# A change to a kernel

A Trainium2 kernel in raw Bass. Each change is traced through the code before it is run; then its result is given, and at the end why.

## The inputs

The reference program's inputs, by name, type and shape:

~~~text
x: float32 [1250, 512]
src: int32 [41250]
dst: int32 [41250]
L0_gnn_W1_rel: float32 [512, 512]
L0_gnn_b1: float32 [512]
L0_gnn_W1_root: float32 [512, 512]
L0_gnn_W2_rel: float32 [512, 512]
L0_gnn_b2: float32 [512]
L0_gnn_W2_root: float32 [512, 512]
L0_ffn_Wr: float32 [512, 8]
L0_ffn_W1: float32 [8, 512, 256]
L0_ffn_b1: float32 [8, 256]
L0_ffn_W2: float32 [8, 256, 512]
L0_ffn_b2: float32 [8, 512]
~~~

## The kernel

This version passes the check below. Parts that the changes do not touch are left out, as marked.

~~~python
import concourse.bass as bass
from concourse import mybir
from contextlib import ExitStack
import itertools
F32, I32, BF16 = mybir.dt.float32, mybir.dt.int32, mybir.dt.bfloat16
ALU, ACT, AX = mybir.AluOpType, mybir.ActivationFunctionType, mybir.AxisListType
P = 128
N, E, D = 1250, 41250, 512
C = D // P
NX, F = 8, 256
FC = F // P
CAP = 512
NQ = -(-N // P)
NS = NQ * P
LIGHT = N - (NQ - 1) * P
SHADOW = P - LIGHT
DROWS = 125
DLEN = E // DROWS
SLOTS = 12
MAXR = 64
FLYING = 3
LW = MAXR + 8
RUN = LW
ZERO = N
TROWS = N + 1 + P
BIG = 3.4028235e38
TOP = 3.3895313892515355e38
EPS = 1e-5
PAIR = 2
SUBS = SLOTS // PAIR
LAP = 2 * SUBS
SPANS = ((0, LIGHT), (P, NS))
SHIFTS = (28, 24, 20, 16, 12, 8, 4, 0)
NEWTON = 3
RSQRT = 4 + 2 * NEWTON
J = P // NX
NC = 10
CN = N // NC
KP = 2
TC = NC * KP
PAIRS = TC // 2
LCAP = 40
LPAD = LCAP + 16
FIXED = 5
MINP = 2 * (FIXED + 1)
NEG = -3e38
PARTS = ((0, 112), (112, CN))
HPARTS = ((0, 1), (1, 2), (2, 4), (4, 6), (6, 8), (8, NC))
HGROUP = [i for i, (lo, hi) in enumerate(HPARTS) for _ in range(lo, hi)]
HEAVY = 3
GROUPS = ((0, 4), (4, 8), (8, NQ))
FIRST = 2
DOWN = 5
class Chain:
    def __init__(self, eng, sem):
        self.eng, self.sem, self.n = eng, sem, 0
    def do(self, ins):
        ins.then_inc(self.sem, 1)
        self.n += 1
        return self.n
    def link(self, ins):
        n = self.do(ins)
        self.eng.wait_ge(self.sem, n)
        return n
def build(nc, x, src, dst, w1_rel, b1, w1_root, w2_rel, b2, w2_root, wr, fw1, fb1, fw2, fb2, out):
    with ExitStack() as ctx:
        def sb(name, shape, dt=F32):
            return ctx.enter_context(nc.sbuf_tensor(name, shape, dt))
        def ps(name, shape, dt=F32):
            return ctx.enter_context(nc.psum_tensor(name, shape, dt))
        def sem(name):
            return ctx.enter_context(nc.semaphore(name))
        def dram(name, shape, dt=F32):
            return nc.dram_tensor(name, shape, dt, kind="Internal").ap()
# ... lines 75 to 80 left out
        ttd = dram("ttd", (NQ, TC * P), BF16)
# ... lines 82 to 87 left out
        idx1 = weights[:, 4 * C * D + NC * 3 * D // 2:4 * C * D + NX * C * F].bitcast(I32)
# ... lines 89 to 107 left out
        ident, ones = sb("ident", [P, P]), sb("ones", [P, P])
        nident, npcol = sb("nident", [P, P], BF16), sb("npcol", [P, 1])
        LT = sb("LT", [P, NS])
        rest_of = LT[:, 0:NQ * LW].rearrange("p (q k) -> p q k", q=NQ)
        left = LT[:, NQ * LW:NQ * (LW + LPAD)].rearrange("p (q k) -> p q k", q=NQ)
        ldiff = weights[:, 8 * C * D:8 * C * D + NQ * LPAD].rearrange("p (q k) -> p q k", q=NQ)
        slots = [sb(f"slots{u}", [P, TC * P // 2]) for u in range(2)]
        sel = [m[:, :].bitcast(BF16).rearrange("p (k m) -> p k m", k=TC) for m in slots]
# ... lines 116 to 137 left out
        stage = weights[:, 12 * C * D - (NC + 2) * D:12 * C * D - 2 * D].rearrange("p (c d) -> p c d", c=NC)
# ... lines 139 to 184 left out
        meta1 = sb("meta1", [1, 2 * NQ + 1], I32)
        both1 = sb("both1", [1, NQ], I32)
        evens, nvalid, base = sb("evens", [NQ, 2], I32), sb("nvalid", [P, NQ]), sb("base", [P, NC])
        fbk, fb2_ = sb("fbk", [P, NQ]), sb("fb2_", [P, NQ])
# ... lines 189 to 191 left out
        over, good, goodi = sb("over", [NQ, 2]), sb("good", [P, 1]), sb("goodi", [1, 1], I32)
# ... lines 193 to 214 left out
        wtok = sb("wtok", [P, NQ, NX])
        prow = ps("prow", [P, 3 * 512])
        pt0, pt1, pg = (prow[:, 512 * i:512 * i + 512] for i in range(3))
        pp = [ps("pp0", [P, 2, 512]), ps("pp1", [P, 2, 512])]
        ph, po = ([pp[i][:, u, :] for u in range(2)] for i in range(2))
        pl = ps("pl", [P, 512])
        names = """x dst small dnx gt gfree gedge gmax edge general w fw fw2 tab src dstf rec recs xs
            ready done fin rT rTe aT aTe gn h sc xin x2 xn nT nTe lg lge xns bn rc ra b2s hc hh hr hm hl nmx exp
            apart_s warm apart_g apart_v out add neg bits bias pairs pa merge mask
            li gr xt xte hb ge ob oe du dg dd dy xo bp wy""".split()
        S = {n: sem("s_" + n) for n in names}
        s_gather = [[sem(f"s_gather{l}_{j}") for j in range(LAP)] for l in range(2)]
        s_ic = [[sem(f"s_ic{l}_{b}") for b in range(2)] for l in range(2)]
        s_sel, s_hot = ([sem(f"{n}{u}") for u in range(2)] for n in ("s_sel", "s_hot"))
        s_rows = [sem(f"s_rows{q}") for q in range(NQ)]
        s_run = [sem(f"s_run{q}") for q in range(NQ)]
        s_hx = [sem(f"s_hx{i}") for i in range(len(HPARTS))]
        s_w1 = [sem(f"s_w1_{e}") for e in range(NX)]
        s_rowsin = [sem(f"s_rowsin{i}") for i in range(3)]
        v, a, t, g, s = nc.vector, nc.scalar, nc.tensor, nc.gpsimd, nc.sync
        cv, ca, ct, cg = (Chain(e, sem(n)) for e, n in ((v, "c_vec"), (a, "c_act"), (t, "c_pe"), (g, "c_pool")))
        def after(eng, chain, n):
            eng.wait_ge(chain.sem, n)
# ... lines 238 to 257 left out
        def select(m, op, base, pat, mult, fill):
            return cg.do(g.affine_select(out=m, in_=m, compare_op=op, fill=fill, base=base, pattern=pat,
                                         channel_multiplier=mult))
# ... lines 261 to 290 left out
        zeros = zrow.bitcast(BF16).unsqueeze(1)
        a.dma_start(hot[CN:CN + 1, :, 0, :], negrow.unsqueeze(1).to_broadcast([1, NC, D])).then_inc(S["neg"], 16)
        a.dma_start(hot[CN:CN + 1, :, 1:3, :].rearrange("p c w d -> p c (w d)"), zeros.to_broadcast([1, NC, 2 * D]))\
            .then_inc(S["neg"], 16)
        for r in range(CN + 1, P):
            a.dma_start(hot[r:r + 1, :, :, :].rearrange("p c w d -> p (c w d)").rearrange("p (i d) -> p i d", d=2 * D),
                        zeros.to_broadcast([1, 3 * NC // 2, 2 * D])).then_inc(S["neg"], 16)
        after(a, cg, n_ident)
        n_nident = ca.do(a.activation(nident[:, :], ident[:, :], ACT.Copy, scale=-1.0))
# ... lines 300 to 309 left out
        HQ = NQ // 2
        xc = x.rearrange("(c p) d -> p c d", p=CN)
        for lo, hi in PARTS:
            s.dma_start(big_x[lo:hi, 0:HQ, :], xc[lo:hi, 0:HQ, :]).then_inc(S["x"], 16)
        s.wait_ge(s_rows[NQ - 1], 16)
        for lo, hi in PARTS:
            s.dma_start(big_x[lo:hi, HQ:NQ, :], xc[lo:hi, HQ:NQ, :]).then_inc(S["x"], 16)
        for i, w in enumerate((w1_rel, w1_root, w2_rel, w2_root)):
            s.dma_start(wraw[:, i, :, :], w.rearrange("(c p) i -> p c i", p=P)).then_inc(S["w"], 16)
# ... lines 319 to 360 left out
        def spread(col, diagf):
            return v.tensor_tensor(diagf.rearrange("p (q k) -> p q k", q=NQ),
                                   ident[:, :].unsqueeze(1).to_broadcast([P, NQ, P]),
                                   col.unsqueeze(2).to_broadcast([P, NQ, P]), ALU.mult)
        def row_on_all(col, diagf):
            after(t, cv, cv.do(spread(col, diagf)))
            return [ct.do(t.matmul(prow[:, i:i + 512], ones[:, :], diagf[:, i:i + 512], start=True, stop=True))
                    if i + 512 <= NS else
                    ct.do(t.matmul(prow[:, i:NS], ones[:, :], diagf[:, i:NS], start=True, stop=True))
                    for i in range(0, NS, 512)]
# ... lines 371 to 412 left out
        for i, first in enumerate((2, 1, 0)):
            s.dma_start(recs[:, 1 + 3 * i:4 + 3 * i, :], ranked[:, first:NQ - 1:3, :]).then_inc(S["recs"], 16)
        s.dma_start(k0i[:, :], recd[N - SHADOW - 1:N - SHADOW, 2:3].to_broadcast([P, 1])).then_inc(S["recs"], 16)
        after(a, cg, n_neg)
        after(a, cv, n_mean)
# ... lines 418 to 423 left out
        for lo, hi in PARTS:
# ... lines 425 to 449 left out
        n_low = {}
        def middle(c):
            b = (pt0, pt1, pg)[c % 3]
            if c >= 3:
                after(t, ca, n_low[c - 3])
            after(t, ca, n_high[c])
            ct.do(t.matmul(b[0:CN, :], ident[0:CN, 0:CN], big_x[0:CN, c, :], start=True, stop=False))
            after(a, ct, ct.do(t.matmul(b[0:CN, :], nident[0:CN, 0:CN], hot[0:CN, c, 0, :], start=False, stop=True)))
            n_mid[c] = ca.do(a.activation(hot[0:CN, c, 1, :], b[0:CN, :], ACT.Copy))
        def low(c):
            b = (pt0, pt1, pg)[c % 3]
            after(t, ca, n_mid[c])
            ct.do(t.matmul(b[0:CN, :], ident[0:CN, 0:CN], big_x[0:CN, c, :], start=True, stop=False))
            ct.do(t.matmul(b[0:CN, :], nident[0:CN, 0:CN], hot[0:CN, c, 0, :], start=False, stop=False))
            after(a, ct, ct.do(t.matmul(b[0:CN, :], nident[0:CN, 0:CN], hot[0:CN, c, 1, :], start=False, stop=True)))
            n_low[c] = ca.do(a.activation(hot[0:CN, c, 2, :], b[0:CN, :], ACT.Copy))
# ... lines 466 to 488 left out
        for q in range(NQ):
            g.indirect_dma_start(runs[:, q, :], None, srcp,
                                 bass.IndirectOffsetOnAxis(starti[:, q:q + 1], 1)).then_inc(s_run[q], 16)
        def input_rows(qs):
            for q in qs:
                g.indirect_dma_start(xs[q], None, x, bass.IndirectOffsetOnAxis(nodei[:, q:q + 1], 0)).then_inc(S["xin"], 16)
        def first_rows(qs):
            for q in qs:
                g.indirect_dma_start(own_row[q], None, tab1,
                                     bass.IndirectOffsetOnAxis(nodei[:, q:q + 1], 0)).then_inc(S["xs"], 16)
        cv.do(v.memset(half3[:, :], 1.5))
        cv.link(v.tensor_scalar(k0s[:, :], shm[:, :], 2.0, -1.0, ALU.mult, ALU.add))
        cv.link(v.tensor_scalar(cap[:, :], k0s[:, :], BIG, None, ALU.mult))
        after(v, cg, n_iota)
        cv.do(v.tensor_copy(pcol[:, :], jji[:, :]))
        n_npcol = cv.do(v.tensor_scalar(npcol[:, :], jji[:, :], -1.0, None, ALU.mult))
        cv.do(v.tensor_scalar(pos[:, :], sdeg[:, :], 0.0, None, ALU.is_gt))
        n_nodei = cv.do(v.tensor_copy(nodei[:, :], node[:, :]))
        after(g, cv, n_nodei)
        input_rows(range(HQ, NQ))
        g.wait_ge(S["tab"], n_tab)
        first_rows(range(HQ, NQ))
        cv.link(v.tensor_tensor(within[:, :, :], kio.unsqueeze(1).to_broadcast([P, NQ, RUN]),
                                scnt[:, :].unsqueeze(2).to_broadcast([P, NQ, RUN]), ALU.is_lt))
        cv.link(v.tensor_copy(nodef[:, :], node[:, :]))
        cv.link(v.tensor_scalar(k0s[:, :], pcol[:, :], float(ZERO + 1), None, ALU.add))
        cv.link(v.tensor_tensor(k0s[:, :], k0s[:, :], nodef[:, 0:1], ALU.subtract))
        cv.link(v.tensor_scalar(k0s[:, :], k0s[:, :], shm[:, :], None, ALU.mult))
        cv.link(v.tensor_tensor(nodef[:, 0:1], nodef[:, 0:1], k0s[:, :], ALU.add))
        n_nodeo = cv.do(v.tensor_copy(nodeo[:, :], nodef[:, :]))
        cv.do(v.memset(left[:, :, :], 0.0))
        for lo, hi in ((0, HQ), (HQ, NQ)):
# ... lines 521 to 575 left out
        def sorted_left(qs):
            n = {q: n_taken for q in qs}
            for it in range(LCAP // 8):
                for q in qs:
                    after(v, cv, n[q])
                    n[q] = cv.do(v.max(out=left[:, q, 8 * it:8 * it + 8], in_=rest_of[:, q, 0:MAXR]))
                if it + 1 < LCAP // 8:
                    for q in qs:
                        after(v, cv, n[q])
                        n[q] = cv.do(v.match_replace(out=rest_of[:, q, :], in_to_replace=left[:, q, 8 * it:8 * it + 8],
                                                     in_values=rest_of[:, q, :], imm_value=0.0))
        def differences(lo, hi):
            after(v, cv, cv.n)
            cv.link(v.tensor_tensor(ldiff[:, lo:hi, :], left[:, lo:hi, :],
                                    fbk[:, lo:hi].unsqueeze(2).to_broadcast([P, hi - lo, LPAD]), ALU.subtract))
            return cv.do(v.scalar_tensor_tensor(ldiff[:, lo:hi, :], left[:, lo:hi, :], 0.0, ldiff[:, lo:hi, :],
                                                ALU.is_gt, ALU.mult))
# ... lines 593 to 606 left out
                                     tloc[:, h * NQ // 2:(h + 1) * NQ // 2, :].rearrange("p q k -> p (q k)"), ident[:, :]))
        low(NC - 1)
        after(a, ct, n_tt)
        n_bits = ca.do(a.activation(tbits[0:NQ * TC // 2, :, :], po[1][0:NQ * TC // 2, 0:2 * P].rearrange("p (h m) -> p h m", h=2),
                                    ACT.Copy))
        after(a, ca, n_bits)
        for h in range(2):
            a.dma_start(ttd.rearrange("(h q) (k m) -> h (q k) m", h=2, m=P)[h, :, :], tbits[0:NQ * TC // 2, h, :])\
                .then_inc(S["bits"], 16)
        after(g, ca, n_low[NC - 1])
        first_rows(range(0, HQ))
        def selectors(q):
            a.dma_start(sel[q % 2].rearrange("p k m -> p (k m)"), ttd[q:q + 1, :].to_broadcast([P, TC * P]))\
                .then_inc(s_sel[q % 2], 16)
        def one_hot(q, u):
            a.wait_ge(s_sel[u], q // 2 * 16 + 16)
            a.activation(sel[u], sel[u], ACT.Abs, bias=npcol[:, :]).then_inc(s_hot[u], 1)
            a.wait_ge(s_hot[u], q // 2 * 2 + 1)
            a.activation(sel[u], sel[u], ACT.Relu, bias=ones[:, 0:1], scale=-1.0).then_inc(s_hot[u], 1)
        a.wait_ge(S["bits"], 32)
        selectors(0)
        cv.link(v.scalar_tensor_tensor(fb2_[:, :], fbk[:, :], float(-ZERO), pos[:, :], ALU.add, ALU.mult))
        cv.link(v.scalar_tensor_tensor(fb2_[:, :], fb2_[:, :], float(ZERO), node[:, :], ALU.add, ALU.subtract))
        cv.link(v.scalar_tensor_tensor(fb2_[:, :], fb2_[:, :], good[:, :], node[:, :], ALU.mult, ALU.add))
        cv.link(v.tensor_scalar(fbk[:, :], fb2_[:, :], 1.0, None, ALU.add))
        after(v, ct, n_starts)
        cv.do(v.tensor_scalar(meta1[:, 0:NQ + 1], pl[0:1, 32:32 + NQ + 1], 0.5, None, ALU.mult))
        n_meta1 = cv.do(v.tensor_scalar(meta1[:, NQ + 1:], pl[0:1, 33 + NQ:33 + 2 * NQ], 0.5, -float(FIXED - 3),
                                        ALU.mult, ALU.add))
        after(v, ct, n_wraw)
        n_lists_first = differences(0, FIRST)
        after(v, cv, n_meta1)
        n_meta = cv.link(v.scalar_tensor_tensor(both1[:, :], meta1[:, 0:NQ], 64.0, meta1[:, NQ + 1:], ALU.mult, ALU.add))
        sorted_left(range(FIRST, NQ))
        n_lists = differences(FIRST, NQ)
        after(a, cv, n_meta1)
        starts1 = [a.value_load(meta1[0:1, q:q + 1], min_val=0, max_val=(NQ - 1) * LCAP // 2) * 2 for q in range(NQ)]
        after(a, cv, n_npcol)
        n_idx1s = {}
        for q in range(NQ):
            if q == 0:
                after(a, cv, n_lists_first)
            if q == FIRST:
                selectors(1)
                one_hot(0, 0)
                after(a, cv, n_lists)
            n_idx1 = n_idx1s[q] = ca.do(a.activation(idx1[:, bass.ds(starts1[q], LPAD)], ldiff[:, q, :], ACT.Identity,
                                        bias=fb2_[:, q:q + 1], scale=good[:, :]))
            after(a, ca, n_idx1)
        one_hot(1, 1)
        after(g, ct, ct.n)
        v.wait_ge(S["tab"], n_tab)
        v.wait_ge(S["src"], 32)
        after(t, cv, n_meta)
        after(t, ca, n_low[NC - 1])
        t.wait_ge(S["neg"], 64)
        t.wait_ge(S["bias"], 48)
        v.sem_inc(S["done"], SUBS)
        g.sem_inc(S["ready"], FLYING)
        tables = (tab1, tab2[0:N + 1, :])
        tabc = tab2[0:N, :].rearrange("(c p) d -> p c d", p=CN)
        for l in range(2):
# ... lines 669 to 673 left out
            def load_indices(i, b):
                s.dma_start(ic[:, b * SLOTS:(b + 1) * SLOTS], idx1[:, bass.ds((i * 2 + b) * SLOTS, SLOTS)])\
                    .then_inc(s_ic[l][b], 16)
# ... lines 677 to 702 left out
            if l:
                for i, (c0, c1) in enumerate(HPARTS):
                    for lo, hi in PARTS:
                        s.dma_start(stage[lo:hi, c0:c1, :], tabc[lo:hi, c0:c1, :]).then_inc(s_hx[i], 16)
            def landed(n, j):
                s.wait_ge(s_gather[l][j], n)
                s.sem_inc(S["ready"], 1)
# ... lines 710 to 717 left out
            n = s.snap(n_pairs_s // LAP * 32 + 32)
            for j in range(LAP - 1):
                with s.If(n_pairs_s % LAP > j):
                    landed(n, j)
            with s.Fori(0, 1):
                s.sem_inc(S["apart_s"], 1)
            g.wait_ge(S["general"], l + 1)
            if l == 0:
                after(g, ca, n_idx1s[FIRST - 1])
                n_pairs = g.value_load(meta1[0:1, NQ:NQ + 1], min_val=NQ * MINP // 2, max_val=NQ * LCAP // 2)
            base_g = n_pairs if l else 0
            def gathers(i, j):
                b, h = j // SUBS, j % SUBS
                g.wait_ge(S["done"], base_g + i * LAP + (j + 1))
                g.sem_inc(S["apart_g"], 1)
                g.wait_ge(S["ready"], base_g + i * LAP + (j + 1))
                g.sem_inc(S["apart_g"], 1)
                if h == 0:
                    g.wait_ge(s_ic[l][b], i * 16 + 16)
                    g.sem_inc(S["apart_g"], 1)
                for k in range(PAIR):
                    g.indirect_dma_start(ring[:, h * PAIR + k, :], None, tables[l],
                                         bass.IndirectOffsetOnAxis(ic[:, j * PAIR + k:j * PAIR + k + 1], 0))\
                        .then_inc(s_gather[l][j], 16)
# ... lines 742 to 745 left out
                with g.If(n_pairs % LAP > j):
                    gathers(n_pairs // LAP, j)
            with g.Fori(0, 1):
                g.sem_inc(S["apart_g"], 1)
            if l == 0:
                for q in range(NQ):
                    g.wait_ge(S["hc"], q + 1)
                    g.indirect_dma_start(tab2, bass.IndirectOffsetOnAxis(nodeo[:, q:q + 1], 0), stage[:, q, :], None)\
                        .then_inc(S["sc"], 16)
                    if q == NQ - 2:
                        input_rows(range(0, HQ))
            good_v = v.value_load(goodi[0:1, 0:1], min_val=0, max_val=1)
            with v.If(good_v == 0):
                if l == 0:
                    v.wait_ge(S["bits"], 32)
                    after(v, ca, n_idx1)
                v.wait_ge(S["gt"], 32 * l + 16)
                v.memset(maxima, -BIG).then_inc(S["gmax"], 1)
                v.wait_ge(S["gmax"], 3 * l + 1)
# ... lines 765 to 782 left out
            def pe_pair(k, j):
                v.wait_ge(S["pairs"], k * PAIRS + (j + 1))
                v.wait_ge(S["pa"], k * PAIRS + j)
                v.tensor_tensor(acc[:, :, :], acc[:, :, :], pp[j % 2][:, :, :], ALU.max).then_inc(S["pa"], 1)
            def in_ring(slot):
                return ring.rearrange("p (h a) d -> p h a d", a=2)[:, bass.ds(slot % SUBS, 1), :, :]\
                    .rearrange("p h a d -> p (h a) d")
            def pool_pair(slot):
                v.wait_ge(S["ready"], first_pair + slot + (FLYING + 1))
                v.wait_ge(S["done"], first_pair + slot + SUBS)
                v.tensor_tensor(accg, accg, in_ring(slot), ALU.max).then_inc(S["done"], 1)
            def first_three(k, lo):
                v.wait_ge(S["ready"], first_pair + lo + (FLYING + 1))
                v.wait_ge(S["pairs"], k * PAIRS + 1)
                v.tensor_tensor(acc[:, :, :], in_ring(lo), pp[0][:, :, :], ALU.max).then_inc(S["pa"], 1)
                v.wait_ge(S["pa"], k * PAIRS + 1)
                v.sem_inc(S["apart_v"], 1)
                if k % NQ == HEAVY:
                    v.wait_ge(S["ready"], first_pair + lo + (FLYING + 2))
                    v.wait_ge(S["done"], first_pair + lo + SUBS)
                    v.scalar_tensor_tensor(accg, carry[:, :].unsqueeze(1).to_broadcast([P, 2, D]), cap[:, :],
                                           in_ring(lo + 1), ALU.min, ALU.max).then_inc(S["done"], 2)
                    pool_pair(lo + 2)
                else:
                    v.wait_ge(S["ready"], first_pair + lo + (FLYING + 3))
                    v.wait_ge(S["done"], first_pair + lo + SUBS)
                    v.tensor_tensor(accg, in_ring(lo + 1), in_ring(lo + 2), ALU.max).then_inc(S["done"], 3)
            def clamp(q):
                v.wait_ge(S["h"], q + 1)
                v.tensor_scalar(stage[:, q, :], own_row[q], TOP, None, ALU.min).then_inc(S["hc"], 1)
            def rest(c):
                v.wait_ge(S["hh"], c + 1)
                v.tensor_tensor(stage[0:CN, c, :], stage[0:CN, c, :], hot[0:CN, c, 0, :], ALU.subtract).then_inc(S["hr"], 1)
            def lowest(c):
                v.wait_ge(S["hm"], c + 1)
                v.tensor_tensor(hot[0:CN, c, 2, :], stage[0:CN, c, :], hot[0:CN, c, 1, :], ALU.subtract).then_inc(S["hl"], 1)
            def add_and_moments(q):
                v.wait_ge(S["gn"], NQ + q + 1)
                v.scalar_tensor_tensor(xs[q], pg, 0.0, xs[q], ALU.max, ALU.add).then_inc(S["x2"], 1)
                v.wait_ge(S["x2"], q + 1)
                v.bn_stats(st2[:, :], xs[q]).then_inc(S["bn"], 1)
                v.wait_ge(S["bn"], 2 * q + 1)
                v.sem_inc(S["apart_v"], 1)
                if q:
                    v.wait_ge(S["xn"], q)
                v.bn_aggr(mv2[:, :], st2[:, :]).then_inc(S["bn"], 1)
            def guess(q):
                v.wait_ge(S["bn"], 2 * q + 2)
                v.sem_inc(S["apart_v"], 1)
                for i, ins in enumerate(itertools.islice(rsqrt_steps(rs2, mv2[:, 1:2], rva, rvb), 4)):
                    ins.then_inc(S["rc"], 1)
                    v.wait_ge(S["rc"], 4 * q + i + 1)
            def normalize(q):
                v.wait_ge(S["bn"], 2 * q + 2)
                v.sem_inc(S["apart_v"], 1)
                done = 0
                for ins in rsqrt_steps(rs2, mv2[:, 1:2], rva, rvb):
                    ins.then_inc(S["rc"], 1)
                    done += 1
                    v.wait_ge(S["rc"], 4 * q + done)
                v.wait_ge(S["nT"], q)
                v.wait_ge(S["xns"], 16 * q)
                v.tensor_scalar(xin[:, :], xs[q], mv2[:, 0:1], rs2[:, 0:1], ALU.subtract, ALU.mult)\
                    .then_inc(S["xn"], 1)
            def merge(k):
# ... lines 848 to 850 left out
                if l:
                    v.scalar_tensor_tensor(acc[:, :, :], accg, BIG, acc[:, :, :], ALU.min, ALU.max).then_inc(S["merge"], 1)
                else:
                    v.tensor_tensor(acc[:, :, :], acc[:, :, :], accg, ALU.max).then_inc(S["merge"], 1)
                v.wait_ge(S["merge"], NQ + 2 * q + 1 if l else q + 1)
                if k:
                    v.wait_ge(S["aT"], k)
                if l == 0:
                    v.tensor_tensor(agg[:, :], acc[:, 0, :], acc[:, 1, :], ALU.max).then_inc(S["fin"], 1)
                    if q == 0:
                        v.wait_ge(S["fin"], 1)
                        cv.link(v.tensor_copy(carry[:, :], agg[:, :]))
                else:
                    v.tensor_tensor(acc[:, 0, :], acc[:, 0, :], acc[:, 1, :], ALU.max).then_inc(S["merge"], 1)
                    v.wait_ge(S["merge"], NQ + 2 * q + 2)
                    v.scalar_tensor_tensor(agg[:, :], acc[:, 0, :], TOP, acc[:, 0, :], ALU.is_lt, ALU.mult)\
# ... lines 867 to 869 left out
            def vec_tile(k):
                q = k % NQ
                both = v.value_load(both1[0:1, q:q + 1], min_val=MINP // 2 - 2, max_val=NQ * LCAP // 2 * 64)
                lo, m = both // 64, both % 64
                if k:
                    v.wait_ge(S["fin"], k)
                    v.sem_inc(S["apart_v"], 1)
                if k == NQ:
                    rest(0)
                    rest(1)
                    lowest(0)
                    rest(2)
                    lowest(1)
                    rest(3)
                    lowest(2)
                    first_three(k, lo)
                    for j in range(1, PAIRS):
                        if j + 3 < NC:
                            rest(j + 3)
                        if j + 2 < NC:
                            lowest(j + 2)
                        pe_pair(k, j)
                        if j == 6:
                            with v.Fori(3, m) as i:
                                pool_pair(lo + i)
                        if j == 7:
                            pool_pair(lo + m)
                        if j == 8:
                            pool_pair(lo + m + 1)
                else:
                    first_three(k, lo)
                    pe_pair(k, 1)
                    pe_pair(k, 2)
                    if l:
                        add_and_moments(q - 1)
                        pe_pair(k, 3)
                        guess(q - 1)
                    else:
                        pe_pair(k, 3)
                    pe_pair(k, 4)
                    if l == 0 and q:
                        clamp(q - 1)
                    pe_pair(k, 5)
                    with v.Fori(3, m) as i:
                        pool_pair(lo + i)
                    pe_pair(k, 6)
                    pe_pair(k, 7)
                    pool_pair(lo + m)
                    pe_pair(k, 8)
                    pool_pair(lo + m + 1)
                    pe_pair(k, 9)
                v.wait_ge(S["done"], first_pair + lo + m + (SUBS + 2))
                v.sem_inc(S["apart_v"], 1)
                merge(k)
            if l:
                v.wait_ge(S["fin"], NQ)
                v.wait_ge(S["gn"], NQ)
                cv.link(v.tensor_scalar(key[:, :], node[:, :], -1.0 / 4096, 2047.0 / 4096, ALU.mult, ALU.add))
                n_diag = cv.do(spread(key[:, :], iddiag))
                cv.do(v.tensor_copy(vals[:, :, :, 0], pcol[:, :].unsqueeze(1).to_broadcast([P, NQ, NX])))
                cv.do(v.tensor_copy(vals[:, :, :, 1], qcol[:, :].unsqueeze(2).to_broadcast([P, NQ, NX])))
                cv.do(v.tensor_scalar(nhi, nodei[:, :], 5, None, ALU.logical_shift_right))
                cv.link(v.tensor_scalar(nlo, nodei[:, :], 31, None, ALU.bitwise_and))
                cv.do(v.tensor_copy(vals[:, :, :, 2], nhi.unsqueeze(2).to_broadcast([P, NQ, NX])))
                cv.do(v.tensor_copy(vals[:, :, :, 3], nlo.unsqueeze(2).to_broadcast([P, NQ, NX])))
                v.wait_ge(S["xin"], 16 * NQ)
            for q in range(NQ):
                vec_tile(l * NQ + q)
            if l == 0:
                clamp(NQ - 1)
            else:
                cv.link(v.tensor_scalar(j15[:, :], jji[:, :], J - 1, None, ALU.bitwise_and))
                cv.do(v.tensor_copy(jf[:, :], j15[:, :]))
                for k, sh in enumerate(SHIFTS):
                    if k:
                        cv.do(v.tensor_scalar(jsh[:, k:k + 1], j15[:, :], sh, None, ALU.logical_shift_left))
                    else:
                        cv.do(v.tensor_scalar(jsh[:, 0:1], j15[:, :], 7, sh, ALU.bitwise_and, ALU.logical_shift_left))
                cv.link(v.tensor_scalar(ti[:, :], jji[:, :], 4, 1, ALU.logical_shift_right, ALU.bitwise_and))
# ... lines 949 to 955 left out
                normalize(NQ - 1)
            def four(dst_bank, in_, event):
                for c in range(C):
                    ins = t.transpose(dst_bank[:, c * P:c * P + P], in_[:, c * P:c * P + P], ident[:, :])
                ins.then_inc(S[event], 1)
            def root(k):
                if k == 0:
                    t.wait_ge(S["xs"], 16 * NQ)
                if k:
                    t.wait_ge(S["rTe"], k)
                if k >= NQ:
                    t.wait_ge(S["h"], k - NQ + 1)
                four(pt0, own_row[k % NQ], "rT")
            def root_product(k, cs):
                if cs[0] == 0:
                    t.wait_ge(S["rTe"], k + 1)
                    if k:
                        t.wait_ge(S["h"] if k <= NQ else S["x2"], k if k <= NQ else k - NQ)
                    t.matmul(pg, ones3[:, :], bias3[:, l, :], start=True, stop=False)
                for c in cs:
                    t.matmul(pg, rootT[:, c, :], wroot[l][:, c, :], start=False, stop=False)
            def neighbours(k):
                t.wait_ge(S["fin"], k + 1)
                four(pt1, agg, "aT")
            def neighbours_product(k, cs=range(C)):
                if cs[0] == 0:
                    t.wait_ge(S["aTe"], k + 1)
                for c in cs:
                    ins = t.matmul(pg, aggT[:, c, :], wrel[l][:, c, :], start=False, stop=c == C - 1)
                if cs[-1] == C - 1:
                    ins.then_inc(S["gn"], 1)
            def turn_rows(q):
                t.wait_ge(S["xn"], q + 1)
                four(pt0, xin, "nT")
            def logits(q):
                t.wait_ge(S["nTe"], q + 1)
                for c in range(C):
                    ins = t.matmul(pl[:, 0:P], wrx[:, c, :, :].rearrange("p e j -> p (e j)"), own_row[q][:, c * P:c * P + P],
                                   start=c == 0, stop=c == C - 1)
                ins.then_inc(S["lg"], 1)
            def pairs(k, js):
                u = k % 2
                for j in js:
                    if j == 0:
                        t.wait_ge(s_hot[u], k // 2 * 2 + 2)
                    if j > 1 or k:
                        t.wait_ge(S["pa"], k * PAIRS + (j - 1))
                    if k == NQ:
                        t.wait_ge(S["hl"], j + 1)
                    for i in range(KP):
                        for w in range(3):
                            ins = t.matmul(pp[j % 2][:, i, :], sel[u][:, j * KP + i, :], hot[:, j, w, :],
                                           start=w == 0, stop=w == 2)
                    ins.then_inc(S["pairs"], 1)
# ... lines 1010 to 1036 left out
            def next_selectors(k):
                a.wait_ge(S["pairs"], k * PAIRS + PAIRS)
                a.dma_start(sel[k % 2].rearrange("p k m -> p (k m)"),
                            ttd[(k + 2) % NQ:(k + 2) % NQ + 1, :].to_broadcast([P, TC * P])).then_inc(s_sel[k % 2], 16)
            def own_rows(k):
                a.wait_ge(S["rT"], k + 1)
                a.activation(rootT[:, :, :].rearrange("p c m -> p (c m)"), pt0, ACT.Copy).then_inc(S["rTe"], 1)
            def aggregate(k):
                a.wait_ge(S["aT"], k + 1)
                a.activation(aggT[:, :, :].rearrange("p c m -> p (c m)"), pt1, ACT.Copy).then_inc(S["aTe"], 1)
            def hidden_rows(q):
                a.wait_ge(S["gn"], q + 1)
                a.activation(own_row[q], pg, ACT.Relu).then_inc(S["h"], 1)
            def middles():
                def high(c):
                    a.wait_ge(s_hx[HGROUP[c]], 32)
                    a.activation(hot[0:CN, c, 0, :], stage[0:CN, c, :], ACT.Copy).then_inc(S["hh"], 1)
                def middle_part(c):
                    a.wait_ge(S["hr"], c + 1)
                    a.activation(hot[0:CN, c, 1, :], stage[0:CN, c, :], ACT.Copy).then_inc(S["hm"], 1)
                high(0)
                high(1)
                for c in range(NC):
                    middle_part(c)
                    if c + 2 < NC:
                        high(c + 2)
            def refine(q):
                a.wait_ge(S["rc"], 4 * q + 4)
                n = 3 * NEWTON * q + 2 * q
                for i in range(NEWTON):
                    a.activation(rvb[:, :], rs2[:, :], ACT.Square).then_inc(S["ra"], 1)
                    a.wait_ge(S["ra"], n + 3 * i + 1)
                    a.activation(rvb[:, :], rvb[:, :], ACT.Identity, bias=half3[:, :], scale=rva[:, :]).then_inc(S["ra"], 1)
                    a.wait_ge(S["ra"], n + 3 * i + 2)
                    a.activation(rs2[:, :], rs2[:, :], ACT.Copy, scale=rvb[:, :]).then_inc(S["ra"], 1)
                    a.wait_ge(S["ra"], n + 3 * i + 3)
                n += 3 * NEWTON
                a.activation(nm2[:, :], mv2[:, 0:1], ACT.Copy, scale=rs2[:, :]).then_inc(S["ra"], 1)
                a.wait_ge(S["ra"], n + 1)
                a.activation(nm2[:, :], nm2[:, :], ACT.Copy, scale=-1.0).then_inc(S["ra"], 1)
                a.wait_ge(S["ra"], n + 2)
                if q:
                    a.wait_ge(S["nT"], q)
                    a.wait_ge(S["xns"], 16 * q)
                a.activation(xin[:, :], xs[q], ACT.Identity, bias=nm2[:, :], scale=rs2[:, :]).then_inc(S["xn"], 1)
            def turned(q):
                a.wait_ge(S["xn"], q + 1)
                a.dma_start(xnd[q * P:q * P + P, :], xin[:, :]).then_inc(S["xns"], 16)
                a.wait_ge(S["nT"], q + 1)
                a.activation(own_row[q], pt0, ACT.Copy).then_inc(S["nTe"], 1)
                a.wait_ge(S["lg"], q + 1)
                a.activation(LT[:, q * P:q * P + P], pl[:, 0:P], ACT.Copy).then_inc(S["lge"], 1)
# ... lines 1089 to 1121 left out
        for i, (lo, hi) in enumerate(SPANS):
# ... lines 1123 to 1136 left out
        def dense_up(k):
            f, (lo, hi) = halves[k][0], GROUPS[halves[k][1]]
            bank = (ph[0], ph[1], po[0], po[1])[k % 4]
            if k >= 4:
                t.wait_ge(S["dg"], k - 3)
            for c in range(C):
                ins = t.matmul(bank[:, 0:(hi - lo) * P].rearrange("p (q m) -> p q m", m=P),
                               w1s[:, 0, c, f * P:f * P + P], turned_rows[:, lo:hi, c, :], start=c == 0, stop=c == C - 1)
            ins.then_inc(S["du"], 1)
        def dense_gelu(k):
            f, (lo, hi) = halves[k][0], GROUPS[halves[k][1]]
            bank = (ph[0], ph[1], po[0], po[1])[k % 4]
            a.wait_ge(S["du"], k + 1)
            a.activation(slots[f][:, lo * P:hi * P], bank[:, 0:(hi - lo) * P], ACT.Gelu, bias=b1c[:, f:f + 1])\
                .then_inc(S["dg"], 1)
        def dense_down(q):
            bank = (po[0], po[1], ph[0], ph[1])[q % 4]
            if q == 0:
                t.wait_ge(S["dg"], len(halves))
                t.wait_ge(S["fw"], 16)
            if q >= 4:
                t.wait_ge(S["dy"], q - 3)
            for f in range(FC):
                ins = t.matmul(bank, slots[f][:, q * P:q * P + P], w2s[:, 0, f, :], start=f == 0, stop=f == FC - 1)
            ins.then_inc(S["dd"], 1)
        def dense_rows(q):
            bank = (po[0], po[1], ph[0], ph[1])[q % 4]
            a.wait_ge(S["dd"], q + 1)
            a.activation(dense_y[:, q, :], bank, ACT.Copy).then_inc(S["dy"], 1)
# ... lines 1166 to 1189 left out
        cg.do(g.iota(lanes, pattern=[[1, P]], base=0, channel_multiplier=0))
        after(g, cg, cg.do(g.iota(quarter, pattern=[[1, 4]], base=0, channel_multiplier=0)))
        n_tri = cg.do(g.tensor_copy(tri_b, tri_f))
        def out_rows(q):
            m = P if q else LIGHT
            g.wait_ge(S["xo"], q + 1)
            g.indirect_dma_start(out, bass.IndirectOffsetOnAxis(nodei[0:m, q:q + 1], 0), xs[q][0:m, :], None)\
                .then_inc(S["out"], 16)
# ... lines 1198 to 1204 left out
        def digits(row, thr, op):
            cv.link(v.tensor_scalar(row_t, row, thr, None, op, ALU.add, accum_out=cn[:, :]))
            cv.link(v.transpose(t32[:, :], cn[:, :].to_broadcast([P, 32])))
            cv.link(v.scalar_tensor_tensor(c32[:, :], t32[:, :], float(CAP), same[:, :], op, ALU.mult,
                                           accum_out=dgt[:, :]))
        cv.link(v.tensor_tensor(th[:, :], Tv[:, :], jsh[:, 0:1], ALU.bitwise_or))
        for k, sh in enumerate(SHIFTS):
# ... lines 1212 to 1235 left out
        def columns(bank, row, of):
            for q in range(NQ):
                n = ct.do(t.matmul(bank[:, q * NX:q * NX + NX], row[:, q * P:q * P + P], of, start=True, stop=True))
            return n
        def tokens(bank):
            return bank[:, 0:NQ * NX].rearrange("p (q e) -> p q e", e=NX)
# ... lines 1242 to 1278 left out
        def weight_rows():
            after(v, ct, n_prefix)
            return cv.do(v.scalar_tensor_tensor(LT[:, :], LT[:, :], rse[:, :], row_m, ALU.mult, ALU.mult))
        def bias_rows(q):
            if q == 0:
                t.wait_ge(S["b2s"], 16)
                after(t, cv, n_wrow)
                t.wait_ge(S["dy"], NQ)
            if q >= 2:
                t.wait_ge(S["xo"], q - 1)
            t.matmul(pp[1][:, q % 2, :], LT[:, q * P:q * P + P], b2_of, start=True, stop=True).then_inc(S["bp"], 1)
        def weigh_dense(q):
            v.wait_ge(S["dy"], q + 1)
            v.scalar_tensor_tensor(xs[q], dense_y[:, q, :], wtok[:, q, 0:1], xs[q], ALU.mult, ALU.add).then_inc(S["wy"], 1)
            v.wait_ge(S["wy"], q + 1)
            v.wait_ge(S["bp"], q + 1)
            v.tensor_tensor(xs[q], xs[q], pp[1][:, q % 2, :], ALU.add).then_inc(S["xo"], 1)
        n_listed, n_list, n_read, n_lists_of = {}, {}, {}, {}
        sums = [m[:, P:P + 28] for m in (pg, pl)]
        def build_list(i):
            e = i + 1
            cv.do(v.tensor_tensor(listed[i % 2], vals[:, :, e, :].unsqueeze(3).to_broadcast([P, NQ, 7, 4]),
                                  inblock[:, :, e, :].unsqueeze(2).to_broadcast([P, NQ, 7, 4]), ALU.mult))
            n_listed[i] = cv.do(v.tensor_tensor(oned[i % 2], lane[:, :, e:e + 1].to_broadcast([P, NQ, P]),
                                                lanes.unsqueeze(1).to_broadcast([P, NQ, P]), ALU.is_equal))
        def sum_list(i):
            after(t, cv, n_listed[i])
            if i >= 2:
                after(t, cv, n_read[i - 2])
            for q in range(NQ):
                n_list[i] = ct.do(t.matmul(sums[i % 2], oned[i % 2][:, q, :],
                                           listed[i % 2][:, q, :, :].rearrange("p v b -> p (v b)"),
                                           start=q == 0, stop=q == NQ - 1))
        def read_list(i):
            e, m = i + 1, fetched[:, i % 2, :]
            after(v, ct, n_list[i])
            n_read[i] = cv.link(v.tensor_copy(m, sums[i % 2]))
            cv.do(v.scalar_tensor_tensor(slot_of[:, e, :], m[:, 4:8], float(P), m[:, 0:4], ALU.mult, ALU.add))
            cv.do(v.scalar_tensor_tensor(node_of[:, e, :], m[:, 8:12], 32.0, m[:, 12:16], ALU.mult, ALU.add))
            cv.link(v.tensor_tensor(weight_of[:, e, :], m[:, 16:20], m[:, 20:24], ALU.add))
            n_lists_of[i] = cv.do(v.tensor_tensor(weight_of[:, e, :], weight_of[:, e, :], m[:, 24:28], ALU.add))
        def evacuate_rows(i):
            for b in range(4):
                v.wait_ge(S["xt"], 4 * i + b + 1)
                v.tensor_copy(rowsT[i % 2][:, :, b * P:b * P + P], (pt0, pt1)[b % 2].rearrange("p (c m) -> p c m", c=C))\
                    .then_inc(S["xte"], 1)
        def turn(i):
            t.wait_ge(s_rowsin[i % 3], 64 * (i // 3) + 64)
            for b in range(4):
                if 4 * i + b >= 2:
                    t.wait_ge(S["xte"], 4 * i + b - 1)
                four((pt0, pt1)[b % 2], rows_e[i % 3][b], "xt")
        def up(i):
            t.wait_ge(s_w1[i + 1], 16)
            t.wait_ge(S["xte"], 4 * i + 4)
            if i:
                t.wait_ge(S["ge"], 2 * i)
            for f in range(FC):
                for c in range(C):
                    ins = t.matmul(pp[0][:, f, :], w1s[:, i + 1, c, f * P:f * P + P], rowsT[i % 2][:, c, :],
                                   start=c == 0, stop=c == C - 1)
                ins.then_inc(S["hb"], 1)
        def down(i):
            t.wait_ge(S["ge"], 2 * i + 2)
            for b in range(4):
                if 4 * i + b >= 2:
                    t.wait_ge(S["oe"], 4 * i + b - 1)
                elif i == 0:
                    t.wait_ge(S["xo"], NQ - 1 + b)
                for f in range(FC):
                    ins = t.matmul(pp[1][:, b % 2, :], hidden[i % 2][:, f, b * P:b * P + P], w2s[:, i + 1, f, :],
                                   start=f == 0, stop=f == FC - 1)
                ins.then_inc(S["ob"], 1)
        def gelus(i):
            for f in range(FC):
                a.wait_ge(S["hb"], 2 * i + f + 1)
                a.activation(hidden[i % 2][:, f, :], pp[0][:, f, :], ACT.Gelu, bias=b1c[:, (i + 1) * FC + f:(i + 1) * FC + f + 1])\
                    .then_inc(S["ge"], 1)
        def weigh(i):
            for b in range(4):
                if b == 0 and i >= 2:
                    a.wait_ge(S["add"], 64 * (i - 1))
                a.wait_ge(S["ob"], 4 * i + b + 1)
                a.activation(own_row[i % 2 * 4 + b], pp[1][:, b % 2, :], ACT.Copy, scale=weight_of[:, i + 1, b:b + 1])\
                    .then_inc(S["oe"], 1)
        def fetch(i):
            after(g, cv, n_lists_of[i])
            if i >= 3:
                g.wait_ge(S["xt"], 4 * (i - 2))
            else:
                g.wait_ge(S["xns"], 16 * NQ)
            for b in range(4):
                g.indirect_dma_start(rows_e[i % 3][b], None, xnd, bass.IndirectOffsetOnAxis(slot_of[:, i + 1, b:b + 1], 0))\
                    .then_inc(s_rowsin[i % 3], 16)
        def add_rows(i):
            if i:
                g.wait_ge(S["add"], 64 * i)
            else:
                g.wait_ge(S["out"], 16 * NQ)
            for b in range(4):
                g.wait_ge(S["oe"], 4 * i + b + 1)
                g.indirect_dma_start(out, bass.IndirectOffsetOnAxis(node_of[:, i + 1, b:b + 1], 0), own_row[i % 2 * 4 + b],
                                     None, compute_op=ALU.add).then_inc(S["add"], 16)
# ... lines 1382 to 1415 left out
NAMES = ["x", "src", "dst", "L0_gnn_W1_rel", "L0_gnn_b1", "L0_gnn_W1_root", "L0_gnn_W2_rel", "L0_gnn_b2",
         "L0_gnn_W2_root", "L0_ffn_Wr", "L0_ffn_W1", "L0_ffn_b1", "L0_ffn_W2", "L0_ffn_b2"]
def kernel(**inputs):
# ... lines 1419 to 1423 left out
    for name in NAMES:
        a = np.ascontiguousarray(inputs[name])
        arrays[f"in_{name}"] = a
        args.append(nc.dram_tensor(f"in_{name}", a.shape, mybir.dt.from_np(a.dtype), kind="ExternalInput").ap())
    out = nc.dram_tensor("out_0", (N, D), F32, kind="ExternalOutput").ap()
# ... lines 1429 to 1431 left out
~~~

## The check

Each version is built for the chip and then run in the instruction-level simulator with its race detector on. The run must end, and the outputs must be finite and agree with the reference within bounds. A version can fail by a data race, a semaphore race, a deadlock, NaN or inf, wrong values, a read of memory that it has not written, or a refusal by the build. The simulator fills memory that was never written with NaN and refuses most reads of bytes that still belong to an earlier tile.

## Change 1, to the kernel above

~~~diff
--- before.py
+++ after.py
@@ -50,6 +50,7 @@
 HEAVY = 3
 GROUPS = ((0, 4), (4, 8), (8, NQ))
 FIRST = 2
+EARLY, LATE = range(0, NC // 2), range(NC // 2, NC)
 DOWN = 5
 class Chain:
     def __init__(self, eng, sem):
@@ -221,7 +222,7 @@
         names = """x dst small dnx gt gfree gedge gmax edge general w fw fw2 tab src dstf rec recs xs
             ready done fin rT rTe aT aTe gn h sc xin x2 xn nT nTe lg lge xns bn rc ra b2s hc hh hr hm hl nmx exp
             apart_s warm apart_g apart_v out add neg bits bias pairs pa merge mask
-            li gr xt xte hb ge ob oe du dg dd dy xo bp wy""".split()
+            li gr xt xte hb ge ob oe du dg dd dy xo bp wy sh oh""".split()
         S = {n: sem("s_" + n) for n in names}
         s_gather = [[sem(f"s_gather{l}_{j}") for j in range(LAP)] for l in range(2)]
         s_ic = [[sem(f"s_ic{l}_{b}") for b in range(2)] for l in range(2)]
@@ -505,7 +506,6 @@
         cv.do(v.tensor_scalar(pos[:, :], sdeg[:, :], 0.0, None, ALU.is_gt))
         n_nodei = cv.do(v.tensor_copy(nodei[:, :], node[:, :]))
         after(g, cv, n_nodei)
-        input_rows(range(HQ, NQ))
         g.wait_ge(S["tab"], n_tab)
         first_rows(range(HQ, NQ))
         cv.link(v.tensor_tensor(within[:, :, :], kio.unsqueeze(1).to_broadcast([P, NQ, RUN]),
@@ -613,8 +613,6 @@
         for h in range(2):
             a.dma_start(ttd.rearrange("(h q) (k m) -> h (q k) m", h=2, m=P)[h, :, :], tbits[0:NQ * TC // 2, h, :])\
                 .then_inc(S["bits"], 16)
-        after(g, ca, n_low[NC - 1])
-        first_rows(range(0, HQ))
         def selectors(q):
             a.dma_start(sel[q % 2].rearrange("p k m -> p (k m)"), ttd[q:q + 1, :].to_broadcast([P, TC * P]))\
                 .then_inc(s_sel[q % 2], 16)
@@ -623,8 +621,18 @@
             a.activation(sel[u], sel[u], ACT.Abs, bias=npcol[:, :]).then_inc(s_hot[u], 1)
             a.wait_ge(s_hot[u], q // 2 * 2 + 1)
             a.activation(sel[u], sel[u], ACT.Relu, bias=ones[:, 0:1], scale=-1.0).then_inc(s_hot[u], 1)
-        a.wait_ge(S["bits"], 32)
-        selectors(0)
+        def selected(chunks):
+            lo, hi = chunks[0] * KP, (chunks[-1] + 1) * KP
+            return sel[0][:, lo:hi, :], ttd[0:1, lo * P:hi * P].to_broadcast([P, (hi - lo) * P])
+        def selectors_of_first(chunks, event):
+            columns, packed = selected(chunks)
+            a.dma_start(columns.rearrange("p k m -> p (k m)"), packed).then_inc(event, 16)
+        def one_hot_of_first(chunks, event, made):
+            columns, _ = selected(chunks)
+            a.wait_ge(event, 16)
+            a.activation(columns, columns, ACT.Abs, bias=npcol[:, :]).then_inc(made, 1)
+            a.wait_ge(made, 1)
+            a.activation(columns, columns, ACT.Relu, bias=ones[:, 0:1], scale=-1.0).then_inc(made, 1)
         cv.link(v.scalar_tensor_tensor(fb2_[:, :], fbk[:, :], float(-ZERO), pos[:, :], ALU.add, ALU.mult))
         cv.link(v.scalar_tensor_tensor(fb2_[:, :], fb2_[:, :], float(ZERO), node[:, :], ALU.add, ALU.subtract))
         cv.link(v.scalar_tensor_tensor(fb2_[:, :], fb2_[:, :], good[:, :], node[:, :], ALU.mult, ALU.add))
@@ -639,20 +647,35 @@
         n_meta = cv.link(v.scalar_tensor_tensor(both1[:, :], meta1[:, 0:NQ], 64.0, meta1[:, NQ + 1:], ALU.mult, ALU.add))
         sorted_left(range(FIRST, NQ))
         n_lists = differences(FIRST, NQ)
+        after(g, cv, n_meta1)
+        n_pairs = g.value_load(meta1[0:1, NQ:NQ + 1], min_val=NQ * MINP // 2, max_val=NQ * LCAP // 2)
+        after(g, ca, n_low[NC - 1])
+        first_rows(range(0, HQ))
+        n_idx1s = {}
+        def index_columns(q, at):
+            n_idx1s[q] = ca.do(a.activation(idx1[:, at], ldiff[:, q, :], ACT.Identity, bias=fb2_[:, q:q + 1],
+                                            scale=good[:, :]))
+            after(a, ca, n_idx1s[q])
+        def start_of(q):
+            return a.value_load(meta1[0:1, q:q + 1], min_val=0, max_val=(NQ - 1) * LCAP // 2) * 2
         after(a, cv, n_meta1)
-        starts1 = [a.value_load(meta1[0:1, q:q + 1], min_val=0, max_val=(NQ - 1) * LCAP // 2) * 2 for q in range(NQ)]
+        starts1 = {1: start_of(1)}
+        after(a, cv, n_lists_first)
+        index_columns(0, slice(0, LPAD))
+        index_columns(1, bass.ds(starts1[1], LPAD))
+        a.wait_ge(S["bits"], 32)
+        selectors_of_first(EARLY, S["sh"])
+        selectors_of_first(LATE, s_sel[0])
+        for q in range(FIRST, NQ):
+            starts1[q] = start_of(q)
         after(a, cv, n_npcol)
-        n_idx1s = {}
-        for q in range(NQ):
-            if q == 0:
-                after(a, cv, n_lists_first)
-            if q == FIRST:
-                selectors(1)
-                one_hot(0, 0)
-                after(a, cv, n_lists)
-            n_idx1 = n_idx1s[q] = ca.do(a.activation(idx1[:, bass.ds(starts1[q], LPAD)], ldiff[:, q, :], ACT.Identity,
-                                        bias=fb2_[:, q:q + 1], scale=good[:, :]))
-            after(a, ca, n_idx1)
+        one_hot_of_first(EARLY, S["sh"], S["oh"])
+        one_hot_of_first(LATE, s_sel[0], s_hot[0])
+        selectors(1)
+        after(a, cv, n_lists)
+        for q in range(FIRST, NQ):
+            index_columns(q, bass.ds(starts1[q], LPAD))
+        n_idx1 = n_idx1s[NQ - 1]
         one_hot(1, 1)
         after(g, ct, ct.n)
         v.wait_ge(S["tab"], n_tab)
@@ -724,7 +747,7 @@
             g.wait_ge(S["general"], l + 1)
             if l == 0:
                 after(g, ca, n_idx1s[FIRST - 1])
-                n_pairs = g.value_load(meta1[0:1, NQ:NQ + 1], min_val=NQ * MINP // 2, max_val=NQ * LCAP // 2)
+                g.wait_ge(S["bits"], 32)
             base_g = n_pairs if l else 0
             def gathers(i, j):
                 b, h = j // SUBS, j % SUBS
@@ -752,6 +775,8 @@
                     g.wait_ge(S["hc"], q + 1)
                     g.indirect_dma_start(tab2, bass.IndirectOffsetOnAxis(nodeo[:, q:q + 1], 0), stage[:, q, :], None)\
                         .then_inc(S["sc"], 16)
+                    if q == NQ - 3:
+                        input_rows(range(HQ, NQ))
                     if q == NQ - 2:
                         input_rows(range(0, HQ))
             good_v = v.value_load(goodi[0:1, 0:1], min_val=0, max_val=1)
@@ -797,6 +822,9 @@
                 v.tensor_tensor(acc[:, :, :], in_ring(lo), pp[0][:, :, :], ALU.max).then_inc(S["pa"], 1)
                 v.wait_ge(S["pa"], k * PAIRS + 1)
                 v.sem_inc(S["apart_v"], 1)
+                if k:
+                    second_and_third(k, lo)
+            def second_and_third(k, lo):
                 if k % NQ == HEAVY:
                     v.wait_ge(S["ready"], first_pair + lo + (FLYING + 2))
                     v.wait_ge(S["done"], first_pair + lo + SUBS)
@@ -810,6 +838,9 @@
             def clamp(q):
                 v.wait_ge(S["h"], q + 1)
                 v.tensor_scalar(stage[:, q, :], own_row[q], TOP, None, ALU.min).then_inc(S["hc"], 1)
+            def clamp_last(q):
+                v.wait_ge(S["gn"], q + 1)
+                v.tensor_scalar(stage[:, q, :], pg, 0.0, TOP, ALU.max, ALU.min).then_inc(S["hc"], 1)
             def rest(c):
                 v.wait_ge(S["hh"], c + 1)
                 v.tensor_tensor(stage[0:CN, c, :], stage[0:CN, c, :], hot[0:CN, c, 0, :], ALU.subtract).then_inc(S["hr"], 1)
@@ -900,6 +931,8 @@
                     first_three(k, lo)
                     pe_pair(k, 1)
                     pe_pair(k, 2)
+                    if k == 0:
+                        second_and_third(k, lo)
                     if l:
                         add_and_moments(q - 1)
                         pe_pair(k, 3)
@@ -936,7 +969,7 @@
             for q in range(NQ):
                 vec_tile(l * NQ + q)
             if l == 0:
-                clamp(NQ - 1)
+                clamp_last(NQ - 1)
             else:
                 cv.link(v.tensor_scalar(j15[:, :], jji[:, :], J - 1, None, ALU.bitwise_and))
                 cv.do(v.tensor_copy(jf[:, :], j15[:, :]))
@@ -996,7 +1029,9 @@
             def pairs(k, js):
                 u = k % 2
                 for j in js:
-                    if j == 0:
+                    if k == 0 and j == EARLY[0]:
+                        t.wait_ge(S["oh"], 2)
+                    if j == (LATE[0] if k == 0 else 0):
                         t.wait_ge(s_hot[u], k // 2 * 2 + 2)
                     if j > 1 or k:
                         t.wait_ge(S["pa"], k * PAIRS + (j - 1))
@@ -1046,6 +1081,8 @@
                 a.activation(aggT[:, :, :].rearrange("p c m -> p (c m)"), pt1, ACT.Copy).then_inc(S["aTe"], 1)
             def hidden_rows(q):
                 a.wait_ge(S["gn"], q + 1)
+                if q == NQ - 1:
+                    a.wait_ge(S["hc"], NQ)
                 a.activation(own_row[q], pg, ACT.Relu).then_inc(S["h"], 1)
             def middles():
                 def high(c):
~~~

### Trace

1. Hunks in order.
   - Constants: `EARLY = range(0, 5)`, `LATE = range(5, 10)`.
   - Semaphores `sh` and `oh` are added.
   - `input_rows(range(HQ, NQ))` leaves the early Pool code and returns in the layer 0 scatter loop at `q == NQ - 3`.
   - `first_rows(range(0, HQ))` moves behind a Pool load of `n_pairs`.
   - `selectors(0)` and `one_hot(0, 0)` are split into two halves.
   - idx1 columns of tiles 0 and 1 are written before the bits wait.
   - Pool gains a bits wait.
   - `second_and_third` is delayed for k = 0.
   - `clamp_last` reads `pg`.
   - `pairs` waits on `oh`, and `hidden_rows(9)` waits on `hc`.

2. Semaphore count. The names come to 78 with the two new ones. Gather adds 24, ic 4, sel and hot 4, rows and runs 20, hx 6, w1 8, rowsin 3 and chains 4: 151 in the printed lists, against the 256 on the core, of which some are reserved. The printed lists do not pass the limit.

3. Halves of sel[0]. KP = 2, so EARLY covers columns 0..9 and LATE 10..19 of TC = 20. The source `ttd[0:1, lo * P:hi * P]` is 0:1280, then 1280:2560, and the targets are the matching contiguous columns. Pair j reads `sel[u][:, j * KP + i, :]`: j = 4 reads 8 and 9 (EARLY), j = 5 reads 10 and 11 (LATE). For k = 0 the waits are `oh` >= 2 at j = 0 and `s_hot[0]` >= 2 at j = 5, each reached only by the Relu of its own half. The split agrees with the reader.

4. Later counts on these semaphores. LATE adds 16 to `s_sel[0]` and 2 to `s_hot[0]`. `next_selectors(0)` brings `s_sel[0]` to 32, and `one_hot(2, 0)` waits for 32, then for `s_hot[0]` >= 3. At k = NQ, u = 0, j = 0 falls under the `else 0` arm and waits for 12, that is six tiles of 2. EARLY's Abs to Relu step waits on `made` >= 1, and `sh` has one DMA of 16. Could next_selectors overwrite a half in use? It waits `pairs` >= 10, after every product of tile 0.

5. The bits wait moved. Before, `a.wait_ge(S["bits"], 32)` preceded every idx1 write, so n_idx1s[1] carried it to Pool. Now tiles 0 and 1 are written first. Pool gets `g.wait_ge(S["bits"], 32)` directly before its gathers. TensorE's first pair product into pp needs `oh`, raised behind the `sh` DMA, which is issued after ACT's own bits wait, and n_bits, which reads po[1], is waited on earlier by ACT. Vector's first write of acc needs `ready` and `pairs`, both downstream. Where tbits lies is in left-out lines, so whether idx1 shares its bytes cannot be read off; idx1 itself spans 31D to 32D of weights, ldiff begins at 32D, and stage is 36D to 46D.

6. idx1 order and starts. Each write is LPAD = 56 wide and spills past its tile, so ascending order matters: 0, 1, then 2..9, each followed by `after(a, ca, n_idx1s[q])`. Tile 0 now uses `slice(0, LPAD)`. Is start 0 equal to zero? The bound of a start is `(NQ - 1) * LCAP // 2` while the total sits at column NQ, so the starts are exclusive sums and the first is 0. starts1 has keys 1 (loaded first) and 2..9, all set before use. `n_idx1` is still the last tile's count for the general path. How Sync picks its index waits is left out; the ca numbers keep their order and meaning.

7. n_pairs moved. `after(g, cv, n_meta1)` covers `meta1[:, 0:NQ + 1]`, written by the preceding cv instruction. Can Vector be waiting for Pool there? n_meta1 needs n_starts from TensorE and the lists from runs, which Pool issued earlier. The moved first_rows keeps `after(g, ca, n_low[NC - 1])`, and its consumer `root(0)` waits `xs` >= 160. Pool issues it before the gathers, as before. No cycle shows.

8. input_rows moved. Pool issues tiles 5..9 after `hc` >= 8 and tiles 0..4 after `hc` >= 9. The sum in `xin` is still 160, and layer 1's Vector waits `16 * NQ` before any `xs[q]` is used in add_and_moments. nodei was covered by `after(g, cv, n_nodei)`, which stays. Could the later landing overwrite something? In the old order those rows had to survive all of layer 0 from an early load, so the intervening layer 0 code did not use these bytes for other data, whatever they alias.

9. second_and_third for k = 0. first_three(0) waits `ready`, does its max, increments `pa` to 1 and waits for it. pe_pair(0, 1) waits `pairs` >= 2 and `pa` >= 1; pe_pair(0, 2) waits 3 and 2. Neither needs `done`. TensorE at j = 3 needs `pa` >= 2, supplied by pe_pair 1. Then `done` rises by 3, after the slot lo read is known complete through `pa`, and before the first pool_pair, which comes after pe_pair 5. Is accg written in time? Yes, pool_pair(3) waits `done` >= first_pair + 3 + SUBS. For k = 3, k = 9 and k = 10, `if k:` calls it at its old place, the HEAVY branch of k = 3 included. The name is defined in the loop body before any call.

10. clamp_last. Vector waits `gn` >= 10 and reads pg with max 0 and min TOP, one PSUM input to SBUF, which VectorE may do. The values equal Relu followed by min. The Trainium skill's PSUM page says ScalarE and VectorE reading one bank and quadrant at once collide. hidden_rows(9) also reads pg, but it first waits `hc` >= 10: clamp(0..8) give 9 and clamp_last the tenth at completion. TensorE's next write of pg, root_product(10), waits `h` >= 10, issued by that same Relu. Both readers therefore finish first, one after the other.

11. Cycle check on that new wait. clamp(8) sits in tile 9 and needs h >= 9, which hidden_rows(8) gives without any hc wait. Tile 9's merge gives fin = 10, then aT, aggregate(9) on ACT and gn = 10; only then do clamp_last and hidden_rows(9) run in turn. The order of calls on ACT is partly left out, but aggregate(9) must precede hidden_rows(9) already for gn. Does anything lean on hc = 10 meaning h = 10? The scatter reads stage, and root(19) waits `h` itself.

12. Operands. The 3-D bf16 activations use `[P, 1]` biases, and npcol is waited for by `after(a, cv, n_npcol)` before both halves. ones is used as before. Selectors(1) is issued later than it was, hence no earlier reuse of slots[1].

13. Weighing. No printed line gives a fault. The riskiest new access is Vector's read of pg beside ACT's, closed by `a.wait_ge(S["hc"], NQ)`. Next comes the early idx1 write before the bits DMA ends, whose tbits location is unseen, with Pool's new bits wait guarding the gathers. The forecast is that the version passes.

Verdict before the run: it passes the check (chance of passing: 83 in 100).

### Result

The version passed the check. It also gave the right result on a Trainium2 chip.

## Why change 1 passed

A near version failed with a data race:

~~~text
PsumBankConflict: PSUM bank conflict (core 0): Activation READ(prow) and the earlier DVE READ(prow) both use PSUM bank 2, partitions 0-31, and nothing orders them: the earlier instruction is DVE instruction #593 and engine Activation is only synchronized with DVE instructions through #592.
[cut]
~~~

From that version to this one:

~~~diff
--- before.py
+++ after.py
@@ -1005,6 +1005,4 @@
                     if k:
                         t.wait_ge(S["h"] if k <= NQ else S["x2"], k if k <= NQ else k - NQ)
-                    if k == NQ:
-                        t.wait_ge(S["hc"], NQ)
                     t.matmul(pg, ones3[:, :], bias3[:, l, :], start=True, stop=False)
                 for c in cs:
@@ -1084,4 +1082,6 @@
             def hidden_rows(q):
                 a.wait_ge(S["gn"], q + 1)
+                if q == NQ - 1:
+                    a.wait_ge(S["hc"], NQ)
                 a.activation(own_row[q], pg, ACT.Relu).then_inc(S["h"], 1)
             def middles():
~~~

The riskiest place is bank 2 of `prow`, which is `pg`. `clamp_last` makes Vector read it, with `v.wait_ge(S["gn"], q + 1)`, while `hidden_rows(9)` reads it on ACT after `a.wait_ge(S["gn"], q + 1)`. One `gn` count of 10 frees both. In the kernel before the change Vector's last clamp read `own_row[q]` after `h`, so ACT alone read this bank at that point.

The line that keeps it right is `a.wait_ge(S["hc"], NQ)`. `clamp(0)` to `clamp(8)` give 9 and `clamp_last` the tenth on completion, so the Relu starts after Vector's read. `root_product(10)` then waits `h` >= 10, so TensorE overwrites `pg` only after both reads.

The near version put the `hc` wait in `root_product` on TensorE instead. That guarded the overwrite but left the two readers unordered. The message says so: "Activation READ(prow) and the earlier DVE READ(prow) both use PSUM bank 2", with Activation synchronized only through DVE #592 and the read being #593. That read is likely `clamp_last`, as the message prints no source line.

The deciding rule is in the PSUM page and the message: two engines' reads of one bank and quadrant must be ordered. The page reports error 1004 and wrong data for such reads; no chip run of the near version is shown.

The trace in hindsight. The forecast was right. Step 10 decided it: it named the read-read collision on `pg` and closed it with `hc` >= 10, the very wait whose absence from ACT failed the near version; step 11 showed that the wait makes no cycle. Recounted: 78 names and 151 printed semaphores, idx1 at 31D to 32D, `s_hot[0]` at 12 for k = 10, `xs` at 160. Step 6's zero first start was inferred from bounds, with the sums unprinted. Steps 5, 8 and 11 rested partly on left-out lines: the place of tbits, what `xs` aliases, ACT's call order. The pass shows no fault there in the run made, without showing which lines order them.

To carry over. When a change makes a second engine read a PSUM bank, check that one of the two readers waits for the other and that they do not merely both wait for the same producer; a wait on the engine that next overwrites the bank does not order them.
